# A change to a kernel

A Trainium2 kernel in raw Bass. Each change is traced through the code before it is run; then its result is given, and at the end why.

## The inputs

The reference program's inputs, by name, type and shape:

~~~text
x: float32 [8, 2048, 64]
adj: int32 [2048, 2048]
L0_gnn_W_w: float32 [64, 64]
L0_gnn_W_b: float32 [64]
L0_gnn_a: float32 [128, 2048]
L1_gnn_Wh: float32 [4, 64, 64]
L1_gnn_bh: float32 [4, 64]
L1_gnn_Wo: float32 [64, 256]
L1_gnn_bo: float32 [64]
L1_gnn_gamma: float32 [64]
L1_gnn_beta: float32 [64]
~~~

## The kernel

This version passes the check below. Parts that the changes do not touch are left out, as marked.

~~~python
from contextlib import ExitStack, contextmanager
import concourse.bass as bass
from concourse import mybir
ALU = mybir.AluOpType
ACT = mybir.ActivationFunctionType
AX = mybir.AxisListType
F32 = mybir.dt.float32
F16 = mybir.dt.float16
BF16 = mybir.dt.bfloat16
I32 = mybir.dt.int32
U32 = mybir.dt.uint32
P = 128
B, N, D = 8, 2048, 64
H = 4
NT = N // P
BD = B * D
BANK = 512
SCALE = 32768.0
MASKED_SCORE = 1e16
EPS = 1e-5
LAYER1 = B * H
INSTANCES = LAYER1 + B
OPERAND_DMAS = 4
G = 4
UNITS = B * NT // G
# ... lines 26 to 29 left out
def build(nc, x, adj, w0, b0, a, wh, bh, wo, bo, gamma, beta, out):
    ctx = ExitStack()
    with ctx:
        def sb(name, shape, dt):
            return ctx.enter_context(nc.sbuf_tensor(name, shape, dt))
# ... lines 35 to 37 left out
        def sem(name):
            if name not in made:
                made[name] = ctx.enter_context(nc.semaphore(name))
            return made[name]
        hT_d = dram("hT_d", [INSTANCES * P, N], F16)
        h_d = dram("h_d", [P, INSTANCES, NT * P], F16)
        z_d = dram("z_d", [P, LAYER1, NT * D], F32)
        mask = sb("mask", [P, NT * N], BF16)
        xs = sb("xs", [P, B * NT * D], F32)
# ... lines 47 to 52 stand in the diff
        w16 = sb("w16", [P, 2, 2, H * D], F16)
        bh_rows = sb("bh_rows", [P, H, D], F32)
        rows = sb("rows", [P, 4, D], F32)
        hsum = sb("hsum", [P, BD], F32)
        s1 = sb("s1", [P, NT, B], F32)
        half_neg = sb("half_neg", [P, NT], F32)
        operands = sb("operands", [P, 3, 2, N], F16)
# ... lines 60 to 62 left out
        v_parts = sb("v_parts", [P, 2, NT * P], F16)
        scores = sb("scores", [P, 2, N], F32)
        probs = sb("probs", [P, 2, N], F32)
        probsT = sb("probsT", [P, 2, 2, 4, BANK], F16)
        probsT_hi, probsT_lo = probsT[:, 0], probsT[:, 1]
        mask_slot = sb("mask_slot", [P, 2, N], BF16)
        outs = sb("outs", [P, 2, NT * D], F32)
# ... lines 70 to 75 left out
        h_hi = probs[:, :, :].rearrange("p u n -> p (u n)").bitcast(F16)
        h_lo = operands[:, 0:2].rearrange("p a u n -> p (a u n)")
        shifted = operands[:, 2, 0, 0:2 * BD]
        a_in = v_parts[:, :, :].rearrange("p u n -> p (u n)").bitcast(F32)
        work = probsT[:, 0].rearrange("p a k n -> p (a k n)").bitcast(F32).rearrange("p (k n) -> p k n", k=4)
        work2 = outs[:, :, :].rearrange("p u n -> p (u n)").rearrange("p (k n) -> p k n", k=4)
        h32 = mask_slot[:, :, :].rearrange("p u n -> p (u n)").bitcast(F32)
        aT = probsT[:, 1].rearrange("p a k n -> p (a k n)").bitcast(F32).rearrange("p (t f) -> p t f", t=NT)
        a_work = (work, h32.rearrange("p (k n) -> p k n", k=4))
        w_nat = scratch[:, 0:7 * D]
        small = sb("small", [P, 4, NT], F32)
# ... lines 87 to 92 left out
        ps = ctx.enter_context(nc.psum_tensor("ps", [P, 8, BANK], F32))
        block = ctx.enter_context(nc.Block())
        def pair(ap):
            return ap.rearrange("p (b c) -> p b c", c=D)
        def attention(first, last, eng, step, peeled=2):
# ... lines 98 to 139 left out
        def strided(eng, first, end, by):
            with eng.Fori(first // by, end // by) as i:
                yield i * by
        def col(ap, i, w=1):
            return ap[:, i * w:(i + 1) * w] if isinstance(i, int) else ap[:, bass.ts(i, w)]
        def gate(eng, name):
            eng.sem_inc(sem(f"{name}_gate"), 1)
        def since(eng, s, n):
            if not (isinstance(n, int) and n <= 0):
                eng.wait_ge(s, n)
# ... lines 150 to 171 left out
        def quads(eng, step):
# ... lines 173 to 177 left out
            for w in range(4):
                step((B - 1) * 4 + w, w, B - 1)
        def h_parts(u):
            return stage16(probs, u, 0, H * G * P)
        def hT_parts(u):
            return stage16(probs, u, H * G * P, H * G * P)
        def banks16(bank, n):
            return ps[:, bank:bank + n, :].rearrange("p a n -> p (a n)").bitcast(F16)
        def outs_free(eng, instance):
            since(eng, sem("outs_taken"), instance - LAYER1 - 1)
        def units(eng, step):
            step(0, 0)
            step(1, 1)
            with strided(eng, 2, UNITS - 2, 2) as k:
                for u in range(2):
                    step(k + u, u)
            step(UNITS - 2, 0)
# ... lines 195 to 200 stand in the diff
            return ps[:, 4 + half, :].bitcast(BF16)
        def turns(g, u):
            return (g - u) * 8 + 16
        def out_slot(tt):
            return ps[:, 6 + tt // 4 % 2, tt % 4 * D:(tt % 4 + 1) * D]
        def products(u):
            return ps[:, 2 + 2 * u:4 + 2 * u, :].rearrange("p a n -> p (a n)").rearrange("p (s h d) -> p s h d", s=G, h=H)
        def by_tiles(parts, part):
            return parts.rearrange("p (h s k d) -> p s h k d", h=H, s=G, k=2)[:, :, :, part, :]
        def stores(k, u):
            return (k - u) * 8
        def half_x1(c):
            return col(xs, c, HALF)
        def half_out(b, half):
            return out[b].rearrange("(p t) c -> p (t c)", t=NT)[:, half * HALF:(half + 1) * HALF]
        def finish(eng, c, u, half, name):
# ... lines 217 to 247 left out
            def centred(v, k):
                total(v, 0)
                then(eng.tensor_scalar(stats[:, 0, :], stats[:, 0, :], -1.0 / D, 0.0, ALU.mult, ALU.add))
                then(eng.tensor_tensor(grid(v), grid(v), over_features(stats[:, 0, :]), ALU.add))
                then(eng.tensor_tensor(squares, v, v, ALU.mult))
                total(squares, 1)
                var = eng.tensor_scalar(stats[:, 1, :], stats[:, 1, :], 1.0 / D, EPS, ALU.mult, ALU.add)
                if last:
                    signal("var", var, k + 1)
                    eng.wait_ge(sem("last_rstd"), k + 1)
                else:
                    then(var)
                    then(eng.tensor_tensor(stats[:, 2, :], stats[:, 1, :], half_neg[:, 0:NT // 2], ALU.pow))
            then(eng.tensor_tensor(grid(y), grid(y), over_features(inverses), ALU.mult))
            then(eng.tensor_tensor(grid(y), grid(y), row(1), ALU.add))
            then(eng.tensor_scalar(squares, y, 0.0, -0.8, ALU.min, ALU.mult))
            then(eng.tensor_tensor(y, y, squares, ALU.add))
            centred(y, 0)
            then(eng.tensor_tensor(grid(y), grid(y), over_features(stats[:, 2, :]), ALU.mult))
            then(eng.tensor_tensor(grid(y), grid(y), row(2), ALU.mult))
            then(eng.tensor_tensor(grid(y), grid(y), row(3), ALU.add))
            then(eng.tensor_tensor(x1, x1, y, ALU.add))
            if half == 1 and not last:
                eng.sem_inc(sem("outs_taken"), 1)
            centred(x1, 1)
            signal("done", eng.tensor_tensor(grid(x1), grid(x1), over_features(stats[:, 2, :]), ALU.mult), n)
# ... lines 274 to 282 stand in the diff
            sp.dma_start(w_nat[0:D, 3 * D:7 * D], wo).then_inc(sem("weights_loaded"), 16)
            sp.dma_start(bh_rows[:, :, :].rearrange("p h d -> p (h d)"),
                         bh.rearrange("h d -> (h d)").rearrange("(o n) -> o n", o=1).to_broadcast([P, H * D])).then_inc(sem("weights_loaded"), 16)
# ... lines 286 to 291 stand in the diff
            load_adj(0, 0)
            load_adj(1, 1)
            with strided(sp, 2, NT, 2) as t:
                for u in range(2):
                    sp.wait_ge(sem("mask_made"), t + u - 1)
                    load_adj(t + u, u)
            sp.wait_ge(sem("lo_made"), NT)
            sp.wait_ge(sem("shift_cleared"), 1)
            sp.wait_ge(sem("hi_made"), NT)
# ... lines 301 to 320 stand in the diff
                    sp.dma_start(v_parts[:, parity, :], h_d[:, i, :] if isinstance(i, int) else h_d[:, bass.ds(i, 1), :]).then_inc(s, 16)
                    return
                to, row, at, rows_ = ((hi_lo, 0, 0, P), (lo_hi, 0, D, D), (lo_hi, D, 0, D))[k]
# ... lines 324 to 332 stand in the diff
                if not (isinstance(g, int) and g == 0):
                    sp.wait_ge(sem("l2_masked1"), g)
                    gate(sp, "sp")
                sp.dma_start(mask_slot[:, 1 - u, :], col(mask, (t + 1) % NT, N)).then_inc(sem(f"mask_staged{1 - u}"), 16)
                k = t - 2 if isinstance(t, int) else OPERAND_DMAS
                if 0 <= k < OPERAND_DMAS and more(instance):
                    if k == 0:
                        sp.wait_ge(sem("l2_weighed"), (instance - LAYER1) * NT)
                        gate(sp, "sp")
                    load_part(instance + 1, 1 - parity, k)
            def more(instance):
                return not isinstance(instance, int) or instance not in (0, LAYER1 - 1, LAYER1, INSTANCES - 1)
            def store_z(i, p):
                sp.wait_ge(sem("out_copied"), i * 4 + 4)
                gate(sp, "sp")
                sp.dma_start(z_d[:, i, :] if isinstance(i, int) else z_d[:, bass.ds(i, 1), :], outs[:, p, :]).then_inc(sem(f"z_stored{p}"), 16)
            def layer1_step(g, i, t, p, back):
                u = t % 2
                for half in range(2):
                    if back(2):
                        sp.wait_ge(sem(f"low{half}"), g - 1)
                        gate(sp, "sp")
                        if half == 0:
                            since(sp, sem("weighed"), g - 3)
# ... lines 357 to 369 left out
            def load_z(b, w):
                sp.dma_start(z_in(w).rearrange("p (h n) -> p h n", h=H),
                             z_d[:, b * H:(b + 1) * H, w * G * D:(w + 1) * G * D] if isinstance(b, int) else
                             z_d[:, bass.ts(b, H), w * G * D:(w + 1) * G * D]).then_inc(sem(f"z_in{w}"), 16)
# ... lines 374 to 408 left out
            for u in range(2):
                sp.wait_ge(sem(f"h2_stored{u}"), 8 * UNITS - 16)
                sp.wait_ge(sem(f"h2T_stored{u}"), 8 * UNITS - 16 * (1 + u))
# ... lines 412 to 419 left out
            for u in range(2):
                sp.wait_ge(sem(f"h2_stored{u}"), 8 * UNITS)
                sp.wait_ge(sem(f"h2T_stored{u}"), 8 * UNITS)
            sp.dma_start(mask_slot[:, 0, :], mask[:, 0:N]).then_inc(sem("mask_staged0"), 16)
            attention(LAYER1, INSTANCES, sp, step, 2 + OPERAND_DMAS)
            sp.wait_ge(sem("mask_staged0"), 16 * (B * NT // 2 + 1))
            sp.wait_ge(sem("last_done"), 1)
            sp.dma_start(half_out(B - 1, 1), half_x1(2 * B - 1)).then_inc(sem("last_stored"), 16)
            sp.wait_ge(sem("last_stored"), 16)
        @block.gpsimd
        def _(pool):
            pool.memset(ident[:, :], 0.0).then_inc(sem("pool_const"), 1)
            pool.memset(node_on[:, :], 1.0).then_inc(sem("pool_const"), 1)
            pool.memset(half_neg[:, :], -0.5).then_inc(sem("pool_const"), 1)
            pool.memset(w0T2[:, :], 0.0).then_inc(sem("w0T2_cleared"), 1)
            pool.memset(shifted[0:1, :], 0.0).then_inc(sem("shift_cleared"), 1)
            pool.wait_ge(sem("pool_const"), 3)
            pool.affine_select(out=ident[:, :], in_=ident[:, :], compare_op=ALU.not_equal, fill=1.0,
                               base=0, pattern=[[-1, P]], channel_multiplier=1).then_inc(sem("pool_const"), 1)
            pool.memset(node_on[0:1, 0:1], 0.0).then_inc(sem("pool_const"), 1)
# ... lines 440 to 457 stand in the diff
                gate(pool, "pool")
                x1 = col(xs, k, G * D).rearrange("p (s c) -> p s c", s=G)
                pool.tensor_copy(x_parts(u)[:, :, 0, :], x1).then_inc(sem("x1_hi"), 1)
                pool.wait_ge(sem("x1_hi"), k + 1)
                gate(pool, "pool")
# ... lines 463 to 469 stand in the diff
                    pool.wait_ge(sem("exp_done"), g)
                    gate(pool, "pool")
                    for half in range(2):
                        if back(3):
                            pool.wait_ge(sem(f"low_turned{half}{u}"), turns(g - 3, u))
                            gate(pool, "pool")
                        w = slice(half * N // 2, (half + 1) * N // 2)
                        pool.tensor_tensor(low[:, u, w], probs[:, u, w], high[:, u, w], ALU.subtract).then_inc(sem(f"low{half}"), 1)
            unrolled(pool, layer1_step)
            def p2_step(k, w, b):
                pool.wait_ge(sem("p2_zhi"), k + 1)
                gate(pool, "pool")
# ... lines 482 to 497 left out
            for k in range(2):
                pool.wait_ge(sem("last_var"), k + 1)
                pool.tensor_tensor(stats[:, 2, :], stats[:, 1, :], half_neg[:, 0:NT // 2], ALU.pow).then_inc(sem("last_rstd"), 1)
            pool.wait_ge(sem("out_stored"), 16 * (2 * B - 1))
        @block.tensor
        def _(pe):
            pe.wait_ge(sem("pool_const"), 7)
            pe.wait_ge(sem("weights_loaded"), 16 * 9)
            pe.transpose(ps[0:D, 0, 0:D], w_nat[0:D, 0:D], ident[0:D, 0:D])
            for k in range(2):
                pe.transpose(ps[0:D, 0, D + k * P:D + (k + 1) * P], w_nat[:, D + k * D:D + (k + 1) * D], ident[:, :])
            for k in range(H):
                last = pe.transpose(ps[0:D, 1, k * D:(k + 1) * D], w_nat[0:D, 3 * D + k * D:3 * D + (k + 1) * D], ident[0:D, 0:D])
            last.then_inc(sem("weights_turned"), 1)
            for q in range(4):
                for j in range(4):
                    last = pe.transpose(ps[:, 2 + q, j * P:(j + 1) * P],
                                        a_in.rearrange("f (p t) -> f t p", t=NT)[:, 4 * q + j, :], ident[:, :])
# ... lines 516 to 532 stand in the diff
            for t in range(NT):
                pe.matmul(ps[:, 4, :], ones16, h_hi[:, t * BD:(t + 1) * BD], start=(t == 0), stop=False)
# ... lines 535 to 558 stand in the diff
                for s in range(G):
                    last = pe.transpose(banks16(u, 1)[:, s * P:(s + 1) * P],
                                        x_parts(u).rearrange("p s k c -> p s (k c)")[:, s, :], ident_h[:, :])
                last.then_inc(sem("p1_xT"), 1)
            def turn_h(k, u):
                pe.wait_ge(sem("p1_lo"), k + 1)
                since(pe, sem("p1_hT_a"), k)
                since(pe, sem("p1_hT_b"), k)
                for c in range(H * G):
                    last = pe.transpose(banks16(6, 2)[:, c * P:(c + 1) * P], h_parts(u)[:, c * P:(c + 1) * P], ident_h[:, :])
                last.then_inc(sem("p1_hT"), 1)
            def p1_step(k, u):
                pe.wait_ge(sem("p1_xT_copied"), k + 1)
                since(pe, sem("p1_lo"), k - 1)
                for s in range(G):
                    o = ps[:, 2 + 2 * u + s // 2, (s % 2) * H * D:(s % 2 + 1) * H * D]
# ... lines 575 to 581 left out
            pe.wait_ge(sem("x1_done"), NT)
# ... lines 583 to 585 left out
            def step(g, u, instance, t, parity, tile):
                def half(c):
                    since(pe, sem(f"l2_masked{c}"), g)
# ... lines 589 to 602 left out
                def weigh(q, lag):
                    pe.wait_ge(sem(f"l2_part_lo{q}"), g - lag + 1)
                    slot, held = (u - lag) % 2, tile(lag)[0]
                    for j in range(4):
                        c = 4 * q + j
                        w, v, v_tail = slice(j * P, (j + 1) * P), slice(c * P, c * P + D), slice(c * P + D, (c + 1) * P)
                        hi, lo = probsT_hi[:, slot, q, w], probsT_lo[:, slot, q, w]
# ... lines 610 to 613 left out
                if t is not None:
                    if isinstance(t, int) and t == 0:
                        pe.wait_ge(sem(f"operands{parity}"), (instance - parity) * (8 * OPERAND_DMAS) + 16 * OPERAND_DMAS)
# ... lines 617 to 622 left out
                if new:
                    pe.wait_ge(sem("l2_exp_done"), g)
                    since(pe, sem("l2_part_lo0"), g - 1)
# ... lines 626 to 629 left out
                if new:
                    since(pe, sem("l2_part_lo3"), g - 1)
                    turn(1, 1 - u)
                    since(pe, sem("l2_part_lo2"), g - 1)
                    turn(2, 1 - u)
                if old:
                    since(pe, sem("l2_out_copied"), g - 2)
                    weigh(0, 2)
                    weigh(1, 2)
            def layer1_step(g, i, t, p, back):
# ... lines 640 to 642 left out
                if live and t == 0:
                    pe.wait_ge(sem(f"operands{p}"), (i - p) * (8 * OPERAND_DMAS) + 16 * OPERAND_DMAS)
# ... lines 645 to 652 left out
                for half in range(2):
                    if live:
                        since(pe, sem(f"masked{half}"), g)
# ... lines 656 to 660 left out
                    if turning:
                        if half == 0:
                            pe.wait_ge(sem("exp_done"), g - 1)
                        since(pe, sem(f"high_copied{half}"), g - 2)
# ... lines 665 to 668 left out
                if back(3):
                    old, held, tt = back(3)
                    if tt % 4 == 0:
                        since(pe, sem("out_copied"), old * 4 + tt // 4 - 1)
# ... lines 673 to 680 left out
            def turn_z(k, w):
                u = w % 2
                pe.wait_ge(sem("p2_zlo"), k + 1)
                since(pe, sem("p2_zT_a"), k - 1)
                since(pe, sem("p2_zT_b"), k - 1)
# ... lines 686 to 688 left out
            def turn_h2(k, u):
                pe.wait_ge(sem("p2_lo"), k + 1)
                since(pe, sem("p2_hT"), k - 1)
# ... lines 692 to 694 left out
            def p2_step(k, w, b):
# ... lines 696 to 698 left out
                since(pe, sem("p2_lo"), k - 1)
# ... lines 700 to 712 left out
            turn_h2(UNITS - 1, 1)
            attention(LAYER1, INSTANCES, pe, step, 4)
        @block.scalar
        def _(act):
            act.wait_ge(sem("a_turned"), 4)
            for q in range(4):
                act.copy(aT[:, 4 * q:4 * q + 4, :], ps[:, 2 + q, :].rearrange("p (j n) -> p j n", j=4)).then_inc(sem("a_copied"), 1)
            with strided(act, 0, NT, 2) as t:
                for u in range(2):
                    act.wait_ge(sem("xT"), t + u + 1)
                    act.wait_ge(sem("h_ready"), t + u)
                    act.copy(work2[:, u, :], ps[:, 4 + u, :]).then_inc(sem("xT_copied"), 1)
                    act.wait_ge(sem("h32"), t + u + 1)
                    act.activation(h_hi[:, bass.ts(t + u, BD)], h32[:, u * BD:(u + 1) * BD], ACT.Copy,
# ... lines 727 to 736 stand in the diff
                act.copy(xT_parts(u), banks16(u, 1)[:, 0:G * P]).then_inc(sem("p1_xT_copied"), 1)
            def copy_hT(k, u):
                act.wait_ge(sem("p1_hT"), k + 1)
                since(act, sem(f"hT_stored{u}"), stores(k, u))
                act.copy(hT_parts(u)[:, 0:2 * G * P], banks16(6, 1)).then_inc(sem("p1_hT_a"), 1)
            def p1_step(k, u):
                act.wait_ge(sem("p1_h"), k + 1)
                since(act, sem("p1_hT"), k - 1)
                since(act, sem(f"h_stored{u}"), stores(k, u))
                act.copy(by_tiles(h_parts(u), 0), products(u)).then_inc(sem("p1_hi"), 1)
# ... lines 747 to 751 left out
            units(act, p1_step)
            copy_hT(UNITS - 1, 1)
            def step(g, u, instance, t, parity, tile):
                if isinstance(t, int) and t == 2:
                    outs_free(act, instance)
                if tile(1):
                    old, tt = tile(1)
                    act.wait_ge(sem("l2_masked1"), g)
                    since(act, sem("l2_turned3"), g - 2)
                    act.activation(probs[:, 1 - u, :], scores[:, 1 - u, :], ACT.Exp, bias=neg_max[:, 1 - u:2 - u], scale=-1.0,
                                   accum_out=col(row_sum[:, old], tt)).then_inc(sem("l2_exp_done"), 1)
                def head(q, slot, n):
                    act.wait_ge(sem(f"l2_turned{q}"), n)
                    act.activation(probsT_hi[:, slot, q, :], ps[:, TURN_BANK[q], :], ACT.Copy, scale=SCALE).then_inc(sem(f"l2_part_hi{q}"), 1)
# ... lines 766 to 769 left out
                if tile(3):
                    old, tt = tile(3)
                    act.wait_ge(sem("l2_weighed"), g - 2)
                    act.activation(col(outs[:, old], tt, D), ps[:, 7, 0:D], ACT.Copy, scale=1.0 / SCALE).then_inc(sem("l2_out_copied"), 1)
                if tile(1):
                    head(1, 1 - u, g)
                    head(2, 1 - u, g)
            def layer1_step(g, i, t, p, back):
                u = t % 2
                if back(1):
                    old, held, tt = back(1)
                    act.wait_ge(sem("max_shifted"), g)
                    since(act, sem("turned1"), g - 2)
                    since(act, sem("low1"), g - 2)
                    act.activation(probs[:, 1 - u, :], scores[:, 1 - u, :], ACT.Exp, bias=shifted_max[:, 1 - u:2 - u], scale=-1.0,
                                   accum_out=row_sum[:, held, tt:tt + 1]).then_inc(sem("exp_done"), 1)
                if back(2):
                    since(act, sem("high_weighed"), g - 3)
                    act.wait_ge(sem("turned1"), g - 1)
                    act.copy(highT[:, u, N // 2:N], high_bank(1)).then_inc(sem("high_copied1"), 1)
            unrolled(act, layer1_step)
            def copy_zT(k, u):
                act.wait_ge(sem("p2_zT"), k + 1)
                since(act, sem("p2_h"), k - 1)
                act.copy(zT_parts(u)[:, 0:2 * G * P], banks16(2 * u, 1)).then_inc(sem("p2_zT_a"), 1)
            def head_z(k, w):
                act.wait_ge(sem("p2_leaky"), k + 1)
                since(act, sem("p2_zT"), k - 3)
                act.copy(z_split(w, 0), z_columns(w)).then_inc(sem("p2_zhi"), 1)
            def p2_step(k, w, b):
# ... lines 800 to 803 left out
                since(act, sem("p2_turned"), k - 1)
                since(act, sem(f"h2_stored{u}"), stores(k, u))
                act.copy(h2_part(u, 0), ps[:, 4 + u, 0:G * D].rearrange("p (s d) -> p s d", s=G)).then_inc(sem("p2_hi"), 1)
                if within(k + 1):
                    copy_zT(k + 1, 1 - u)
            for w in range(3):
                head_z(w, w)
            copy_zT(0, 0)
            quads(act, p2_step)
# ... lines 813 to 819 stand in the diff
            dve.wait_ge(sem("w0T2_cleared"), 1)
            for k in range(2):
                dve.tensor_copy(w0T2[k * D:(k + 1) * D, k * D:(k + 1) * D], ps[0:D, 0, 0:D]).then_inc(sem("weights_copied"), 1)
            for k, wT in enumerate((ps[0:D, 0, D:D + H * D], ps[0:D, 1, 0:H * D])):
                for half in range(2):
                    w = slice(half * D, (half + 1) * D)
                    dve.tensor_copy(w16[w, k, 0, :], wT).then_inc(sem("w16_hi"), 1)
                dve.wait_ge(sem("w16_hi"), 2 * k + 2)
                for half in range(2):
                    w = slice(half * D, (half + 1) * D)
                    dve.tensor_tensor(w16[w, k, 1, :], wT, w16[0:D, k, 0, :], ALU.subtract).then_inc(sem("w16_lo"), 1)
            dve.wait_ge(sem("a_copied"), 4)
            b0_all = rows[:, 0:1, :].to_broadcast([P, B, D])
            with strided(dve, 0, NT, 2) as t:
                for u in range(2):
                    dve.wait_ge(sem("h_ready"), t + u + 1)
                    hv = pair(h32[:, u * BD:(u + 1) * BD])
                    dve.tensor_tensor(hv, pair(ps[:, 6 + u, :]), b0_all, ALU.add).then_inc(sem("h32"), 1)
                    dve.wait_ge(sem("h32"), t + u + 1)
                    prod = pair(h32[:, 2 * BD:3 * BD])
                    dve.tensor_tensor(prod, hv, aT[:, bass.ds(t + u, 1), 0:D].to_broadcast([P, B, D]), ALU.mult).then_inc(sem("s1_prod"), 1)
                    dve.wait_ge(sem("s1_prod"), t + u + 1)
                    dve.tensor_reduce(s1[:, t + u, :], prod, AX.X, ALU.add).then_inc(sem("s1_made"), 1)
                    dve.wait_ge(sem("s1_made"), t + u + 1)
                    dve.wait_ge(sem("hi_made"), t + u + 1)
                    dve.scalar_tensor_tensor(h_lo[:, bass.ts(t + u, BD)], h32[:, u * BD:(u + 1) * BD], node_on[:, bass.ds(t + u, 1)],
                                             h_hi[:, bass.ts(t + u, BD)], ALU.mult, ALU.subtract).then_inc(sem("lo_made"), 1)
                    dve.wait_ge(sem(f"adj_loaded{u}"), t * 8 + 16)
                    dve.tensor_scalar(mask[:, bass.ts(t + u, N)].rearrange("p (t q) -> p t q", t=NT),
                                      adj_slot[:, u, :].rearrange("p (q t) -> p t q", t=NT), 0.0, None, ALU.is_gt).then_inc(sem("mask_made"), 1)
# ... lines 850 to 904 stand in the diff
                dve.tensor_copy(hT_parts(u)[:, 2 * G * P:4 * G * P], banks16(7, 1)).then_inc(sem("p1_hT_b"), 1)
            def p1_step(k, u):
                dve.wait_ge(sem("p1_hi"), k + 1)
                dve.tensor_tensor(by_tiles(h_parts(u), 1), products(u), by_tiles(h_parts(u), 0), ALU.subtract).then_inc(sem("p1_lo"), 1)
                if within(k - 1):
                    copy_hT(k - 1, 1 - u)
            units(dve, p1_step)
            copy_hT(UNITS - 1, 1)
            def step(g, u, instance, t, parity, tile):
                def masked(c):
# ... lines 915 to 917 left out
                    w = slice(c * 2 * BANK, (c + 1) * 2 * BANK)
                    if c == 0:
                        dve.wait_ge(sem(f"mask_staged{u}"), (g - u) * 8 + 16)
                        since(dve, sem("l2_exp_done"), g - 1)
# ... lines 922 to 926 left out
                def remainder(q, slot, n):
                    dve.wait_ge(sem(f"l2_part_hi{q}"), n)
                    dve.scalar_tensor_tensor(probsT_lo[:, slot, q, :], ps[:, TURN_BANK[q], :], SCALE, probsT_hi[:, slot, q, :],
                                             ALU.mult, ALU.subtract).then_inc(sem(f"l2_part_lo{q}"), 1)
# ... lines 931 to 941 left out
                if tile(1):
                    new, tt = tile(1)
                    dve.wait_ge(sem("l2_exp_done"), g)
                    dve.reciprocal(col(row_inv[:, new], tt), col(row_sum[:, new], tt)).then_inc(sem("l2_inverse"), 1)
            def layer1_step(g, i, t, p, back):
                u = t % 2
                for c in range(2):
                    if t < NT:
                        dve.wait_ge(sem(f"scores{c}"), g + 1)
                        if c == 0:
                            since(dve, sem("exp_done"), g - 1)
# ... lines 953 to 960 left out
                if t < NT:
                    dve.wait_ge(sem("masked1"), g + 1)
                    dve.tensor_scalar(shifted_max[:, u:u + 1], neg_max[:, u:u + 1], LOG_SCALE, None, ALU.add).then_inc(sem("max_shifted"), 1)
                if back(2):
                    dve.wait_ge(sem("turned0"), g - 1)
                    since(dve, sem("high_weighed"), g - 3)
                    dve.tensor_copy(highT[:, u, 0:N // 2], high_bank(0)).then_inc(sem("high_copied0"), 1)
                    old, held, tt = back(2)
                    if tt % 4 == 3:
                        dve.wait_ge(sem("exp_done"), g - 1)
                        dve.reciprocal(row_inv[:, held, tt - 3:tt + 1], row_sum[:, held, tt - 3:tt + 1]).then_inc(sem("inverse"), 1)
                if back(4) and back(4)[2] % 4 == 3:
# ... lines 973 to 976 left out
                    if k == 0:
                        gate(dve, "dve")
                        since(dve, sem(f"z_stored{held}"), (old - held) * 8)
# ... lines 980 to 985 left out
            dve.wait_ge(sem("mask_ready"), NT)
            dve.wait_ge(sem("bias_made"), 1)
            unrolled(dve, layer1_step)
            def copy_zT(k, u):
                dve.wait_ge(sem("p2_zT"), k + 1)
                since(dve, sem("p2_h"), k - 1)
                dve.tensor_copy(zT_parts(u)[:, 2 * G * P:4 * G * P], banks16(2 * u + 1, 1)).then_inc(sem("p2_zT_b"), 1)
            def copy_h2T(k, u):
                dve.wait_ge(sem("p2_turned"), k + 1)
                since(dve, sem(f"h2T_stored{u}"), stores(k, u))
                dve.tensor_copy(h2T_parts(u), banks16(6 + u, 1)[:, 0:G * P]).then_inc(sem("p2_hT"), 1)
            def leaky_z(k, w):
                dve.wait_ge(sem(f"z_in{w}"), (k - w) * 4 + 16)
                dve.scalar_tensor_tensor(z_in(w), z_in(w), 0.2, z_in(w), ALU.mult, ALU.max).then_inc(sem("p2_leaky"), 1)
# ... lines 1000 to 1016 left out
            dve.wait_ge(sem("l2_out_copied"), B * NT)
            dve.wait_ge(sem("l2_inverse"), B * NT)
            dve.wait_ge(sem("f_done"), 2 * B - 1)
# ... lines 1020 to 1037 left out
~~~

## The check

Each version is built for the chip and then run in the instruction-level simulator with its race detector on. The run must end, and the outputs must be finite and agree with the reference within bounds. A version can fail by a data race, a semaphore race, a deadlock, NaN or inf, wrong values, a read of memory that it has not written, or a refusal by the build. The simulator fills memory that was never written with NaN and refuses most reads of bytes that still belong to an earlier tile.

## Change 1, to the kernel above

~~~diff
--- before.py
+++ after.py
@@ -47,6 +47,7 @@
         x_btc = xs[:, :].rearrange("p (b t c) -> p b t c", b=B, t=NT)
         ident = sb("ident", [P, P], F32)
         ident16 = sb("ident16", [P, P], BF16)
+        off_diagonal = sb("off_diagonal", [P, P], BF16)
         ident_h = sb("ident_h", [P, P], F16)
         node_on = sb("node_on", [P, NT], F32)
         w0T2 = sb("w0T2", [P, P], F32)
@@ -195,6 +196,8 @@
             step(UNITS - 1, 1)
         def within(k):
             return not isinstance(k, int) or 0 <= k < UNITS
+        def centred(i):
+            return a_work[i % 2][:, 2, :] if i // 2 % 2 == 0 else work2[:, i % 2, :]
         ones16 = operands[:, 2, 1, 0:P]
         TURN_BANK = (4, 5, 6, 5)
         def high_bank(half):
@@ -274,9 +277,6 @@
             assert last or len(steps) == FINISH_STEPS
         @block.sync
         def _(sp):
-            for b in range(B):
-                sp.dma_start(xs[:, b * NT * D:(b + 1) * NT * D],
-                             x[b].rearrange("(p t) c -> p (t c)", t=NT)).then_inc(sem("x_loaded"), 16)
             sp.dma_start(w_nat[0:D, 0:D], w0).then_inc(sem("weights_loaded"), 16)
             sp.dma_start(w_nat[:, D:3 * D].rearrange("p (k c) -> p k c", k=2),
                          wh.rearrange("(k h) d c -> (h d) k c", k=2)).then_inc(sem("weights_loaded"), 16)
@@ -286,6 +286,9 @@
             sp.dma_start(a_in, a).then_inc(sem("weights_loaded"), 16)
             for k, row in enumerate((b0, bo, gamma, beta)):
                 sp.dma_start(rows[:, k, :], row.rearrange("(o c) -> o c", o=1).to_broadcast([P, D])).then_inc(sem("weights_loaded"), 16)
+            for b in range(B):
+                sp.dma_start(xs[:, b * NT * D:(b + 1) * NT * D],
+                             x[b].rearrange("(p t) c -> p (t c)", t=NT)).then_inc(sem("x_loaded"), 16)
             def load_adj(t, u):
                 sp.dma_start(adj_slot[:, u, :],
                              adj.rearrange("(p t) m -> p (t m)", t=NT)[:, bass.ts(t, N)]).then_inc(sem(f"adj_loaded{u}"), 16)
@@ -301,20 +304,21 @@
             for lo, hi in ((0, 112), (112, 127)):
                 sp.dma_start(shifted[lo + 1:hi + 1, 0:BD], h_hi[lo:hi, (NT - 1) * BD:NT * BD]).then_inc(sem("shifted_in"), 16)
                 sp.dma_start(shifted[lo + 1:hi + 1, BD:2 * BD], h_lo[lo:hi, (NT - 1) * BD:NT * BD]).then_inc(sem("shifted_in"), 16)
-            with sp.Fori(0, B) as b:
+            def serve_units(b):
                 for j in range(NT // G):
                     u = j % 2
                     k = b * (NT // G) + j
                     sp.wait_ge(sem("p1_lo"), k + 1)
-                    sp.dma_start(h_d[:, bass.ts(b, H), j * G * P:(j + 1) * G * P],
+                    sp.dma_start(h_d[:, b * H:(b + 1) * H, j * G * P:(j + 1) * G * P] if isinstance(b, int) else
+                                 h_d[:, bass.ts(b, H), j * G * P:(j + 1) * G * P],
                                  h_parts(u).rearrange("p (h n) -> p h n", h=H)).then_inc(sem(f"h_stored{u}"), 16)
                     sp.wait_ge(sem("p1_hT_a"), k + 1)
                     sp.wait_ge(sem("p1_hT_b"), k + 1)
-                    sp.dma_start(hT_d[bass.ts(b, H * P), j * G * P:(j + 1) * G * P].rearrange("(h q) n -> q h n", h=H),
+                    sp.dma_start((hT_d[b * H * P:(b + 1) * H * P, j * G * P:(j + 1) * G * P] if isinstance(b, int) else
+                                  hT_d[bass.ts(b, H * P), j * G * P:(j + 1) * G * P]).rearrange("(h q) n -> q h n", h=H),
                                  hT_parts(u).rearrange("p (h n) -> p h n", h=H)).then_inc(sem(f"hT_stored{u}"), 16)
-            for u in range(2):
-                sp.wait_ge(sem(f"h_stored{u}"), 8 * UNITS)
-                sp.wait_ge(sem(f"hT_stored{u}"), 8 * UNITS)
+            with sp.Fori(0, B - 1) as b:
+                serve_units(b)
             def load_part(i, parity, k):
                 s = sem(f"operands{parity}")
                 if k == 3:
@@ -324,9 +328,17 @@
                 at = i * P + at
                 sp.dma_start(to[row:row + rows_, parity, :],
                              hT_d[at:at + rows_, :] if isinstance(i, int) else hT_d[bass.ds(at, rows_), :]).then_inc(s, 16)
-            for i in range(2):
-                for k in range(OPERAND_DMAS):
-                    load_part(i, i, k)
+            for u in range(2):
+                sp.wait_ge(sem(f"h_stored{u}"), 8 * (UNITS - NT // G))
+                sp.wait_ge(sem(f"hT_stored{u}"), 8 * (UNITS - NT // G))
+            for k in range(OPERAND_DMAS):
+                load_part(0, 0, k)
+            serve_units(B - 1)
+            for k in range(OPERAND_DMAS):
+                load_part(1, 1, k)
+            for u in range(2):
+                sp.wait_ge(sem(f"h_stored{u}"), 8 * UNITS)
+                sp.wait_ge(sem(f"hT_stored{u}"), 8 * UNITS)
             def step(g, u, instance, t, parity, tile):
                 if t is None:
                     return
@@ -440,18 +452,18 @@
             pool.wait_ge(sem("pool_const"), 5)
             pool.tensor_copy(ident16[:, :], ident[:, :]).then_inc(sem("pool_const"), 1)
             pool.tensor_copy(ident_h[:, :], ident[:, :]).then_inc(sem("pool_const"), 1)
+            pool.tensor_scalar(off_diagonal[:, :], ident[:, :], -1.0, 1.0, ALU.mult, ALU.add).then_inc(sem("off_made"), 1)
             pool.wait_ge(sem("x_loaded"), 16 * B)
             with strided(pool, 0, NT, 2) as t:
                 for u in range(2):
                     pool.wait_ge(sem("xT"), t + u)
                     gate(pool, "pool")
                     pool.tensor_copy(pair(work[:, u, :]), x_btc[:, :, t + u, :]).then_inc(sem("x_staged"), 1)
-            with strided(pool, 0, NT, 2) as i:
-                for v in range(2):
-                    w = slice(v * B, (v + 1) * B)
-                    pool.wait_ge(sem("a_var"), i + v + 1)
-                    gate(pool, "pool")
-                    pool.tensor_tensor(small[:, 3, w], small[:, 2, w], half_neg[:, 0:B], ALU.pow).then_inc(sem("a_rstd"), 1)
+            for i in range(NT):
+                w = slice(i % 2 * B, (i % 2 + 1) * B)
+                pool.wait_ge(sem("a_var"), i + 1)
+                since(pool, sem("x1_done"), i - 1)
+                pool.tensor_tensor(small[:, 3, w], small[:, 2, w], half_neg[:, 0:B], ALU.pow).then_inc(sem("a_rstd"), 1)
             pool.wait_ge(sem("x1_done"), NT)
             def part_step(k, u):
                 since(pool, sem("p1_xT"), k - 1)
@@ -463,7 +475,17 @@
                 pool.tensor_tensor(x_parts(u)[:, :, 1, :], x1, x_parts(u)[:, :, 0, :], ALU.subtract).then_inc(sem("x1_lo"), 1)
             pool.tensor_copy(bias.rearrange("p (b h) d -> p b (h d)", h=H),
                              bh_rows[:, :, :].rearrange("p (o h) d -> p o (h d)", o=1).to_broadcast([P, B, H * D])).then_inc(sem("bias_made"), 1)
-            units(pool, part_step)
+            def mask_step(t):
+                m = col(mask, t, N)
+                pool.tensor_scalar(m, m, -1.0, MASKED_SCORE, ALU.add, ALU.mult).then_inc(sem("mask_scaled"), 1)
+                pool.wait_ge(sem("mask_scaled"), t + 1)
+                gate(pool, "pool")
+                d = mask[:, t * (N + P):t * (N + P) + P]
+                pool.tensor_tensor(d, d, off_diagonal[:, :], ALU.mult).then_inc(sem("mask_ready"), 1)
+            for t in range(NT):
+                part_step(2 * t, 0)
+                part_step(2 * t + 1, 1)
+                mask_step(t)
             def layer1_step(g, i, t, p, back):
                 u = 1 - t % 2
                 if back(1):
@@ -516,17 +538,36 @@
                 last.then_inc(sem("a_turned"), 1)
             pe.wait_ge(sem("weights_copied"), 2)
             pe.wait_ge(sem("a_copied"), 4)
-            with strided(pe, 0, NT, 2) as t:
-                for u in range(2):
-                    pe.wait_ge(sem("x_staged"), t + u + 1)
-                    for k in range(4):
-                        last = pe.transpose(ps[:, 4 + u, k * P:(k + 1) * P], work[:, u, k * P:(k + 1) * P], ident[:, :])
-                    last.then_inc(sem("xT"), 1)
-                    pe.wait_ge(sem("xT_copied"), t + u + 1)
-                    pe.wait_ge(sem("h32"), t + u)
-                    for k in range(4):
-                        last = pe.matmul(ps[:, 6 + u, k * P:(k + 1) * P], work2[:, u, k * P:(k + 1) * P], w0T2[:, :], start=True, stop=True)
-                    last.then_inc(sem("h_ready"), 1)
+            def make_h(t, u):
+                pe.wait_ge(sem("x_staged"), t + 1)
+                for k in range(4):
+                    last = pe.transpose(ps[:, 4 + u, k * P:(k + 1) * P], work[:, u, k * P:(k + 1) * P], ident[:, :])
+                last.then_inc(sem("xT"), 1)
+                pe.wait_ge(sem("xT_copied"), t + 1)
+                since(pe, sem("h32"), t)
+                for k in range(4):
+                    last = pe.matmul(ps[:, 6 + u, k * P:(k + 1) * P], work2[:, u, k * P:(k + 1) * P], w0T2[:, :], start=True, stop=True)
+                last.then_inc(sem("h_ready"), 1)
+            def products(sweep, u, t, hi, lo, start, stop):
+                for j in range(4):
+                    m = mask[:, t * N + sweep * (4 * P) + j * P:t * N + sweep * (4 * P) + (j + 1) * P] if isinstance(t, int) else \
+                        mask[:, bass.ds(t * N + (sweep * (4 * P) + j * P), P)]
+                    pe.matmul(ps[:, 4 * u + j, :], m, hi, start=start, stop=False)
+                    last = pe.matmul(ps[:, 4 * u + j, :], m, lo, start=False, stop=stop)
+                return last
+            def products_of(sweep, u, t, start):
+                pe.wait_ge(sem("mask_made"), t + 1)
+                if sweep == 0:
+                    pe.wait_ge(sem("lo_made"), t)
+                products(sweep, u, t, col(h_hi, t - 1, BD), col(h_lo, t - 1, BD), start, False)
+            def products_shifted(sweep, u, start):
+                return products(sweep, u, 0, shifted[:, 0:BD], shifted[:, BD:2 * BD], start, True)
+            make_h(0, 0)
+            make_h(1, 1)
+            for t in range(2, NT):
+                make_h(t, t % 2)
+                products_of(0, 0, t - 1, t == 2)
+            products_of(0, 0, NT - 1, False)
             pe.wait_ge(sem("hi_made"), NT)
             pe.wait_ge(sem("lo_made"), NT)
             pe.wait_ge(sem("ones_made"), 1)
@@ -535,24 +576,15 @@
                 last = pe.matmul(ps[:, 4, :], ones16, h_lo[:, t * BD:(t + 1) * BD], start=False, stop=(t == NT - 1))
             last.then_inc(sem("hsum_ready"), 1)
             pe.wait_ge(sem("shifted_in"), 16 * 4)
+            products_shifted(0, 0, False).then_inc(sem("neigh_ready"), 1)
             pe.wait_ge(sem("hsum_copied"), 1)
-            with strided(pe, 0, NT // 4, 2) as sweep:
-                for u in range(2):
-                    pe.wait_ge(sem("neigh_free"), 4 * (sweep + u) + 4)
-                    pe.wait_ge(sem("mask_made"), 1)
-                    def products(t, hi, lo, start, stop):
-                        for j in range(4):
-                            m = mask[:, bass.ds(t * N + (sweep + u) * (4 * P) + j * P, P)]
-                            pe.matmul(ps[:, 4 * u + j, :], m, hi, start=start, stop=False)
-                            last = pe.matmul(ps[:, 4 * u + j, :], m, lo, start=False, stop=stop)
-                        return last
-                    products(0, shifted[:, 0:BD], shifted[:, BD:2 * BD], True, False)
-                    with pe.Fori(1, NT - 1) as t:
-                        pe.wait_ge(sem("mask_made"), t + 1)
-                        products(t, h_hi[:, bass.ts(t - 1, BD)], h_lo[:, bass.ts(t - 1, BD)], False, False)
-                    pe.wait_ge(sem("mask_made"), NT)
-                    products(NT - 1, h_hi[:, (NT - 2) * BD:(NT - 1) * BD], h_lo[:, (NT - 2) * BD:(NT - 1) * BD],
-                             False, True).then_inc(sem("neigh_ready"), 1)
+            for sweep in range(1, 4):
+                u = sweep % 2
+                if sweep >= 2:
+                    pe.wait_ge(sem("neigh_free"), 4 * (sweep - 1))
+                for t in range(1, NT):
+                    products_of(sweep, u, t, t == 1)
+                products_shifted(sweep, u, False).then_inc(sem("neigh_ready"), 1)
             def turn_x1(k, u):
                 since(pe, sem("x1_lo"), k + 1)
                 since(pe, sem("p1_xT_copied"), k - 1)
@@ -727,10 +759,21 @@
                                    scale=node_on[:, bass.ds(t + u, 1)]).then_inc(sem("hi_made"), 1)
             act.wait_ge(sem("hsum_ready"), 1)
             act.copy(hsum[:, :], ps[:, 4, :]).then_inc(sem("hsum_copied"), 1)
-            with strided(act, 0, NT, 2) as i:
-                for v in range(2):
-                    act.wait_ge(sem("a_centred"), i + v + 1)
-                    act.square(a_work[v][:, 3, :], a_work[v][:, 2, :]).then_inc(sem("a_squared"), 1)
+            def normalize(i):
+                sm = small[:, :, i % 2 * B:(i % 2 + 1) * B]
+                act.wait_ge(sem("a_rstd"), i + 1)
+                for b in range(B):
+                    scaled = act.activation(x_btc[:, b, i, :], pair(centred(i))[:, b, :], ACT.Copy, scale=sm[:, 3, b:b + 1])
+                scaled.then_inc(sem("x1_done"), 1)
+            for i in range(NT):
+                if i % 2 == 0 and i:
+                    normalize(i - 2)
+                    normalize(i - 1)
+                act.wait_ge(sem("a_centred"), i + 1)
+                since(act, sem("a_ssq"), i - 1)
+                act.square(a_work[i % 2][:, 3, :], centred(i)).then_inc(sem("a_squared"), 1)
+            normalize(NT - 2)
+            normalize(NT - 1)
             def copy_xT(k, u):
                 act.wait_ge(sem("p1_xT"), k + 1)
                 since(act, sem("p1_h"), k - 1)
@@ -813,7 +856,6 @@
             attention(LAYER1, INSTANCES, act, step, 4)
         @block.vector
         def _(dve):
-            dve.sem_inc(sem("neigh_free"), 8)
             dve.wait_ge(sem("weights_loaded"), 16 * 9)
             dve.memset(ones16, 1.0).then_inc(sem("ones_made"), 1)
             dve.wait_ge(sem("weights_turned"), 1)
@@ -850,55 +892,56 @@
             dve.wait_ge(sem("hsum_copied"), 1)
             def over(ap):
                 return ap.rearrange("p (b o) -> p b o", o=1).to_broadcast([P, B, D])
-            with strided(dve, 0, NT, 8) as i0:
-                for j in range(0, 8, 2):
-                    if j % 4 == 0:
-                        dve.wait_ge(sem("neigh_ready"), i0 // 4 + j // 4 + 1)
-                    both = [(v, i0 + j + v, a_work[v], small[:, :, v * B:(v + 1) * B]) for v in range(2)]
-                    for v, i, w, sm in both:
-                        dve.tensor_tensor(pair(w[:, 0, :]), pair(ps[:, j + v, :]), aT[:, bass.ds(i, 1), D:P].to_broadcast([P, B, D]),
-                                          ALU.mult).then_inc(sem("neigh_free"), 1)
-                    for v, i, w, sm in both:
-                        dve.wait_ge(sem("neigh_free"), i + 9)
-                        dve.tensor_reduce(sm[:, 0, :], pair(w[:, 0, :]), AX.X, ALU.add).then_inc(sem("s2_made"), 1)
-                    for v, i, w, sm in both:
-                        dve.wait_ge(sem("s2_made"), i + 1)
-                        dve.tensor_tensor(sm[:, 1, :], sm[:, 0, :], s1[:, i, :], ALU.add).then_inc(sem("s_sum"), 1)
-                    for v, i, w, sm in both:
-                        dve.wait_ge(sem("s_sum"), i + 1)
-                        dve.tensor_scalar(sm[:, 1, :], sm[:, 1, :], node_on[:, bass.ds(i, 1)], None, ALU.mult).then_inc(sem("s_made"), 1)
-                    for v, i, w, sm in both:
-                        dve.wait_ge(sem("s_made"), i + 1)
-                        dve.tensor_tensor(pair(w[:, 0, :]), pair(hsum[:, :]), over(sm[:, 1, :]), ALU.mult).then_inc(sem("hp"), 1)
-                    for v, i, w, sm in both:
-                        dve.wait_ge(sem("hp"), i + 1)
-                        dve.scalar_tensor_tensor(w[:, 1, :], w[:, 0, :], 0.01, w[:, 0, :], ALU.mult, ALU.max).then_inc(sem("hp_leaky"), 1)
-                    for v, i, w, sm in both:
-                        dve.wait_ge(sem("hp_leaky"), i + 1)
-                        dve.tensor_tensor(pair(w[:, 1, :]), pair(w[:, 1, :]), x_btc[:, :, i, :], ALU.add).then_inc(sem("a_y"), 1)
-                    for v, i, w, sm in both:
-                        dve.wait_ge(sem("a_y"), i + 1)
-                        dve.tensor_reduce(sm[:, 0, :], pair(w[:, 1, :]), AX.X, ALU.add).then_inc(sem("a_mean"), 1)
-                    for v, i, w, sm in both:
-                        dve.wait_ge(sem("a_mean"), i + 1)
-                        dve.scalar_tensor_tensor(pair(w[:, 2, :]), over(sm[:, 0, :]), -1.0 / D, pair(w[:, 1, :]),
-                                                 ALU.mult, ALU.add).then_inc(sem("a_centred"), 1)
-                    for v, i, w, sm in both:
-                        dve.wait_ge(sem("a_squared"), i + 1)
-                        dve.tensor_reduce(sm[:, 2, :], pair(w[:, 3, :]), AX.X, ALU.add).then_inc(sem("a_ssq"), 1)
-                    for v, i, w, sm in both:
-                        dve.wait_ge(sem("a_ssq"), i + 1)
-                        dve.tensor_scalar(sm[:, 2, :], sm[:, 2, :], 1.0 / D, EPS, ALU.mult, ALU.add).then_inc(sem("a_var"), 1)
-                    for v, i, w, sm in both:
-                        dve.wait_ge(sem("a_rstd"), i + 1)
-                        dve.wait_ge(sem("a_centred"), i + 1)
-                        dve.tensor_tensor(x_btc[:, :, i, :], pair(w[:, 2, :]), over(sm[:, 3, :]), ALU.mult).then_inc(sem("x1_done"), 1)
-            with dve.Fori(0, NT) as t:
-                d = mask[:, bass.ds(t * (N + P), P)]
-                dve.tensor_tensor(d, d, ident16[:, :], ALU.max).then_inc(sem("mask_diag"), 1)
-                dve.wait_ge(sem("mask_diag"), t + 1)
-                m = mask[:, bass.ts(t, N)]
-                dve.tensor_scalar(m, m, -1.0, MASKED_SCORE, ALU.add, ALU.mult).then_inc(sem("mask_ready"), 1)
+            def spread(i):
+                v, sm = i % 2, small[:, :, i % 2 * B:(i % 2 + 1) * B]
+                dve.wait_ge(sem("a_squared"), i + 1)
+                dve.tensor_reduce(sm[:, 2, :], pair(a_work[v][:, 3, :]), AX.X, ALU.add).then_inc(sem("a_ssq"), 1)
+            def variance(i):
+                sm = small[:, :, i % 2 * B:(i % 2 + 1) * B]
+                dve.wait_ge(sem("a_ssq"), i + 1)
+                dve.tensor_scalar(sm[:, 2, :], sm[:, 2, :], 1.0 / D, EPS, ALU.mult, ALU.add).then_inc(sem("a_var"), 1)
+            for i0 in range(0, NT, 2):
+                if i0 % 4 == 0:
+                    dve.wait_ge(sem("neigh_ready"), i0 // 4 + 1)
+                both = [(i, a_work[i % 2], small[:, :, i % 2 * B:(i % 2 + 1) * B]) for i in (i0, i0 + 1)]
+                for i, w, sm in both:
+                    dve.tensor_tensor(pair(w[:, 0, :]), pair(ps[:, i % 8, :]), aT[:, i:i + 1, D:P].to_broadcast([P, B, D]),
+                                      ALU.mult).then_inc(sem("neigh_free"), 1)
+                for i, w, sm in both:
+                    dve.wait_ge(sem("neigh_free"), i + 1)
+                    dve.tensor_reduce(sm[:, 0, :], pair(w[:, 0, :]), AX.X, ALU.add).then_inc(sem("s2_made"), 1)
+                for i, w, sm in both:
+                    dve.wait_ge(sem("s2_made"), i + 1)
+                    dve.tensor_tensor(sm[:, 1, :], sm[:, 0, :], s1[:, i, :], ALU.add).then_inc(sem("s_sum"), 1)
+                for i, w, sm in both:
+                    dve.wait_ge(sem("s_sum"), i + 1)
+                    dve.tensor_scalar(sm[:, 1, :], sm[:, 1, :], node_on[:, i:i + 1], None, ALU.mult).then_inc(sem("s_made"), 1)
+                for i, w, sm in both:
+                    dve.wait_ge(sem("s_made"), i + 1)
+                    dve.tensor_tensor(pair(w[:, 0, :]), pair(hsum[:, :]), over(sm[:, 1, :]), ALU.mult).then_inc(sem("hp"), 1)
+                if i0:
+                    for i in (i0 - 2, i0 - 1):
+                        spread(i)
+                    for i in (i0 - 2, i0 - 1):
+                        variance(i)
+                for i, w, sm in both:
+                    dve.wait_ge(sem("hp"), i + 1)
+                    dve.scalar_tensor_tensor(w[:, 1, :], w[:, 0, :], 0.01, w[:, 0, :], ALU.mult, ALU.max).then_inc(sem("hp_leaky"), 1)
+                for i, w, sm in both:
+                    dve.wait_ge(sem("hp_leaky"), i + 1)
+                    dve.tensor_tensor(pair(w[:, 1, :]), pair(w[:, 1, :]), x_btc[:, :, i, :], ALU.add).then_inc(sem("a_y"), 1)
+                for i, w, sm in both:
+                    dve.wait_ge(sem("a_y"), i + 1)
+                    dve.tensor_reduce(sm[:, 0, :], pair(w[:, 1, :]), AX.X, ALU.add).then_inc(sem("a_mean"), 1)
+                for i, w, sm in both:
+                    dve.wait_ge(sem("a_mean"), i + 1)
+                    since(dve, sem("x1_done"), i - 3)
+                    dve.scalar_tensor_tensor(pair(centred(i)), over(sm[:, 0, :]), -1.0 / D, pair(w[:, 1, :]),
+                                             ALU.mult, ALU.add).then_inc(sem("a_centred"), 1)
+            for i in (NT - 2, NT - 1):
+                spread(i)
+            for i in (NT - 2, NT - 1):
+                variance(i)
             def copy_hT(k, u):
                 dve.wait_ge(sem("p1_hT"), k + 1)
                 since(dve, sem(f"hT_stored{u}"), stores(k, u))
~~~

### Trace

1. Hunks in diff order.
   - New tile `off_diagonal` [P,P] BF16, 256 B per partition.
   - New `centred(i)`, alternating between `a_work[i%2][:,2]` and `work2[:,i%2]`.
   - sp: the `x` loads move behind the weight loads.
   - sp: the store loop becomes `serve_units`; batches 0..6 run in a Fori, the operand load of instance 0 comes before batch 7, and that of instance 1 after it. The full store waits move last.
   - pool: `off_diagonal` is made, the `a_rstd` loop is static without a gate, and `mask_step` is interleaved with `part_step`.
   - PE: `make_h` is interleaved with sweep 0 and the shifted product is put last; `neigh_free` is rebased.
   - ACT: squares plus `normalize`.
   - DVE: the `sem_inc` of 8 is dropped, `spread`/`variance` are delayed, and the mask loop is removed.

2. Tile and loads. `off_diagonal` reads `ident` after `pool_const` 5 (three memsets, the select, `node_on`), so `ident` is complete. The writer is pool and the reader is pool on the same partitions; before the read pool waits for its own later `mask_scaled`. BF16 output from a GpSimd `tensor_scalar` in SBUF touches no PSUM. The space total cannot be formed because lines 60-62, 70-75 and 87-92 are left out; growth is 256 B. For the `x` move, pool still waits `x_loaded` 128, and PE and DVE `weights_loaded` 144.

3. PE sweep 0: can it deadlock or read early? At t=2, `make_h(2,0)` needs `x_staged` 3, `xT_copied` 3 and `h32` 2. DVE produces `h32` 2 from `h_ready` 2, already given by `make_h(1,1)`. Then `products_of(0,0,1,True)` waits `mask_made` 2 and `lo_made` 1, which DVE reaches with tiles 0 and 1 using `hi_made` 2. At t=9, tile 8 needs `mask_made` 9 and `lo_made` 8 while `h_ready` is 10. The last call, tile 15, needs `mask_made` 16 and `lo_made` 15. No cycle.

4. PSUM banks. Sweep 0 writes banks 0-3. Weights in banks 0-1 were read by DVE before its first `mask_made`; banks 2-3 were drained by `a_copied` 4. `make_h` uses 4-7 and the sum uses 4. Sweep 1 takes 4-7 after `hsum_copied` 1 and `lo_made` 16. Sweep 2 waits `neigh_free` 4 and sweep 3 waits 8, matching DVE reads of banks 0-3 and 4-7. Each bank gets start once (tile 1) and stop on the shifted product. DVE waits `neigh_ready` 1, 2, 3, 4 at i0 = 0, 4, 8, 12, and four increments exist. Its reduce waits `neigh_free` i+1, matching the lost 8.

5. Normalisation slots. `centred` repeats every 4: i=4 writes the slot of i=0 after `x1_done` 1, and ACT's square of it was covered by `a_squared`. Square i=2 overwrites `a_work[0][:,3]` after `a_ssq` 1. `small[:,3]` for i=2 is written by pool after `x1_done` 1. Could `spread(2)` overwrite `small[:,2]` while pool still reads it for i=0? `spread(2)` waits `a_squared` 3, and ACT issued that square after `normalize(1)`, which waits `a_rstd` 2. Ordered.

6. Does this phase progress? DVE at i0=2 takes `a_squared` 1 and 2, makes `a_var` 2, and pool makes `a_rstd` 2. ACT normalizes 0 and 1, then squares 2 when `a_centred` is 3. At i0=4 DVE needs `x1_done` 1 and 2, already given. The tail runs `spread(14)`, `spread(15)`, both variances, and ACT's two final normalizations give `x1_done` 16. The eight activations of one `normalize` share one increment on the last; the Trainium skill, "PSUM — Partial Sum Buffer", calls ScalarE's queue strict FIFO.

7. Mask values. Before: diagonal raised to 1, then (m-1)*1e16 gives 0. Now: (m-1)*1e16, then the diagonal times 0 gives a zero and other entries times 1 stay. Tile 15's diagonal starts at 15*2176 = 32640 and ends at 32768, the tile's end. `part_step` gets k = 0..31, which is UNITS. `mask_ready` reaches 16, for which DVE waits. Pool begins after `x1_done` 16, behind all sweeps that read the mask.

8. Early operand load: is its source complete? Before it sp waits each store semaphore for 8*(32-4) = 224, which is 14 stores of 16: batches 0..6. Instance 0 is in batch 0, so `hT_d` and `h_d` are written. Destinations are `operands` and `v_parts` parity 0; `h_lo` and `shifted` there are dead. Where `x_parts` and `xT_parts` live is in left-out lines.

9. What did the old full wait order besides DRAM? Formerly sp waited `h_stored{u}` and `hT_stored{u}` for 8*UNITS = 256 before any load, so PE's `pe.wait_ge(sem(f"operands{p}"), ...)` for i=0 (value 64) also implied that every store had finished reading its SBUF source. That source is `stage16(probs, u, ...)` for both `h_parts` and `hT_parts`. Now `operands0` reaches 64 with stores only up to unit 27 complete.

10. Follow the next writer of `probs`. Layer 1 on ACT at g=1, u=1 writes `probs[:, 1 - u, :]`, slot 0, after `max_shifted` 1; `turned1` and `low1` are skipped at n = -1. `max_shifted` comes from DVE's `masked1` 1, from PE scores of g=0, from `operands0` 64. DVE's extra waits are `mask_ready` 16 and `bias_made` 1, both from pool compute.

11. Does an earlier wait on ACT cover the stores of unit 30 (slot 0)? `p1_step(30)` waits `h_stored0` at `stores(30,0)` = 240 and `copy_hT(30)` waits `hT_stored0` 240: both are unit 28's stores. Unit 30's stores bring 256, which in the printed code only sp waits for, after `load_part(1, 1, k)`. `operands1`, loaded after batch 7's stores were issued, is not needed until i=1. Issue by sp is not completion either: the Trainium skill, "DMA: Bandwidth & Descriptors", says only the full semaphore count shows a DMA has finished.

12. The same holds for slot 1: ACT at g=2 writes `probs[:,1]`, while unit 31's `h_stored1` and `hT_stored1` DMAs are waited at 240 only. Layer 2 differs: its `mask_slot` DMA follows `h2_stored` 256. Layer 1's printed DVE waits name no `mask_staged`. Left-out PE lines 640-652 are unchanged, so the printed chain is what remains.

13. Weighing. The PE sweeps, normalisation and mask rewrite close with counts. The lost order between the last batch's DMA reads of `probs` and the first layer-1 exponentials has no printed wait, on any schedule, and is met before any output comparison. The forecast is a data race in SBUF.

Verdict before the run: it fails with a data race (chance of passing: 15 in 100).

### Result

The version failed with a data race.

~~~text
RaceCondition: Single-core race (core 0)
WRITE(probs) without proper synchronization with prior op READ(probs) that updates h_stored0 to 256, but this WRITE only waited on h_stored0 >= 240. The prior op is SDMA packets on HWDGE queue of SP (qSPDynamicHW) engines 0,1,2,3,4,5,6,7,8,9,10,11,12,13,14,15 (#101 on engine 0).
Prior Instruction I-193 :  SP DMACopy wait:S[p1_lo]>=31 out=[dt.float16@h_d_set+58368:[[81920, 128], [2048, 4], [1, 512]]] in=[dt.float16@probs_set:[[8192, 128], [512, 4], [1, 512]]] queue=qSPDynamicHW mode=Copy oob_is_err=True cce_op=AluOpType.bypass single_packet=False ant_dge_precooked=True  update:S[h_stored0]+=16
Current Instruction I-16670 : ACT Activation wait:S[max_shifted]>=1 out=[dt.float32@probs_set:[[4096, 128], [1, 2048]], dt.float32@row_sum_set:[[32, 128], [1, 1]]] in=[dt.float32@scores_set:[[4096, 128], [1, 2048]], dt.float32@shifted_max_set:[[2, 128], [1, 1]], -1, 0] func=ActivationFunctionType.Exp  update:S[exp_done]++1
~~~

## Trying a fix

Steps 10 and 11 found it: I-193 is unit 30's `h_d` store, bringing `h_stored0` to 256; I-16670 is ACT's first `Exp` into `probs`, covered only to 240. Step 12 adds slot 1. ACT must await 256 on all four store semaphores; `operands0` then need not imply it.

~~~diff
--- before.py
+++ after.py
@@ -795,4 +795,7 @@
             units(act, p1_step)
             copy_hT(UNITS - 1, 1)
+            for u in range(2):
+                act.wait_ge(sem(f"h_stored{u}"), 8 * UNITS)
+                act.wait_ge(sem(f"hT_stored{u}"), 8 * UNITS)
             def step(g, u, instance, t, parity, tile):
                 if isinstance(t, int) and t == 2:
~~~

Each semaphore gets 16 stores of 16, so 256 means every read of `probs` has ended before ACT's first layer-1 `Exp`. ACT has already issued `copy_hT(UNITS - 1, 1)`, the last thing sp needs from it, so no cycle forms, and the early operand load stays. The remaining risk is a later fault that this race hid, through a left-out alias or in the numbers of the mask rewrite; a pass is more likely. Chance of passing: 82 in 100.

The patched version passed the check.

The pass confirms that waiting for 256 on all four store semaphores removes the race without a deadlock; the patched version was not run on a chip. The patch cures the fault. It orders slightly more than the race needs: the slot 0 `Exp` also waits for slot 1's stores, first needed at g = 2. "ACT must await 256" is too strong: an earlier wait in the chain to `max_shifted` could carry that order. The early load of instance 0 stays.

## Why change 1 failed

The deciding rule, from the Trainium skill, "DMA: Bandwidth & Descriptors", is that the full semaphore count, not an earlier one, shows a DMA has finished, its reads of SBUF included. Before the change, sp's waits for `8 * UNITS` ahead of every `load_part` supplied that order through `operands0`. A chip is exposed too: a late store could send exponentials to `h_d` or `hT_d` for batch 7. How often that happens was not measured.

The trace in hindsight. Steps 9 to 11 decided it, and they hold: the removed order behind `operands0`, the slot 0 write at g = 1, and the 240 against 256.

Step 12 extends the fault to slot 1, which the message does not name, but the patch waits for that slot's stores too. Step 12 also leaned on the left-out lines among PE lines 640-652 adding no ordering; the message supports that for slot 0. Step 8 left the location of `x_parts` and `xT_parts` open, and the patched version's pass reports no fault there. The sweeps, normalisation and mask rewrite stand in the patched version unchanged.

To carry over. When a load is moved ahead of a full wait on earlier stores, list everything the load's semaphore used to imply, including that those stores had finished reading their SBUF source, and find the next engine instruction that writes that source, and the wait that orders it after those stores.
